# A change to a kernel

A Trainium2 kernel in raw Bass. Each change is traced through the code before it is run; then its result is given, and at the end why.

## The inputs

From the reference program:

~~~python
kernel_name = 'mk_gnn_preln_d1_gnn_r8_2a7d73'
_drawn_inputs = setup_inputs
def setup_inputs(seed: int=0):
    np.random.seed(seed)
    _w = jnp.asarray
    def _rec_inputs():
        import jax
        import jax.numpy as jnp
        _gk = jax.random.key(seed)
        x = -0.0001006 + 1 * jax.random.normal(jax.random.fold_in(_gk, 1), (12500, 96), jnp.float32)
        src = jax.random.randint(jax.random.fold_in(_gk, 2), (400000,), 0, 12500, jnp.int32)
        dst = jnp.minimum((12500 * jax.random.uniform(jax.random.fold_in(_gk, 3), (400000,)) ** 2.0).astype(jnp.int32), 99999)
        _o = jnp.argsort(dst, stable=True)
        src = src[_o]
        dst = dst[_o]
        edge_attr_32 = 0.000196303 + 1.00016 * jax.random.normal(jax.random.fold_in(_gk, 11), (400000, 32), jnp.float32)
        return (x, src, dst, edge_attr_32)
    x, src, dst, edge_attr_32 = _rec_inputs()
    def _L0_gnn_setup():
        import jax, jax.numpy as jnp
        import numpy as np
        N, E = (6250, 100000)
        DIN = DOUT = 96
        DE = 32
        def _egnn_conv(x, src, dst, edge_attr, W_msg, W_edge, W_root, b):
            msg = x[src] @ W_msg + edge_attr @ W_edge
            agg = jax.ops.segment_max(msg, dst, num_segments=x.shape[0])
            agg = jnp.where(jnp.isneginf(agg), 0.0, agg)
            return agg + x @ W_root + b
        key = jax.random.key(seed)
        ks = jax.random.split(key, 10)
        rn = lambda k, sh, sc: jax.random.normal(k, sh, jnp.float32) * sc
        return {'X': rn(ks[0], (N, DIN), 1.0), 'edge_index': jax.random.randint(ks[1], (2, E), 0, N, jnp.int32), 'edge_attr': rn(ks[2], (E, DE), 1.0), 'W1_msg': rn(ks[3], (DIN, DOUT), DIN ** (-0.5)), 'W1_edge': rn(ks[4], (DE, DOUT), DE ** (-0.5)), 'W1_root': rn(ks[5], (DIN, DOUT), DIN ** (-0.5)), 'b1': jnp.zeros((DOUT,), jnp.float32), 'W2_msg': rn(ks[6], (DOUT, DOUT), DOUT ** (-0.5)), 'W2_edge': rn(ks[7], (DE, DOUT), DE ** (-0.5)), 'W2_root': rn(ks[8], (DOUT, DOUT), DOUT ** (-0.5)), 'b2': jnp.zeros((DOUT,), jnp.float32)}
    _L0_gnn_all = _L0_gnn_setup()
    _L0_gnn_in = {k: v for k, v in _L0_gnn_all.items() if k in ('W1_msg', 'W1_edge', 'W1_root', 'b1', 'W2_msg', 'W2_edge', 'W2_root', 'b2')}
    del _L0_gnn_all
    return {'x': x, 'src': src, 'dst': dst, 'edge_attr_32': edge_attr_32, 'L0_gnn_W1_msg': _L0_gnn_in['W1_msg'], 'L0_gnn_W1_edge': _L0_gnn_in['W1_edge'], 'L0_gnn_W1_root': _L0_gnn_in['W1_root'], 'L0_gnn_b1': _L0_gnn_in['b1'], 'L0_gnn_W2_msg': _L0_gnn_in['W2_msg'], 'L0_gnn_W2_edge': _L0_gnn_in['W2_edge'], 'L0_gnn_W2_root': _L0_gnn_in['W2_root'], 'L0_gnn_b2': _L0_gnn_in['b2']}
def setup_inputs(seed=0):
    import zlib
    import numpy as np
    out = dict(_drawn_inputs(seed))
    spreads = {'L0_gnn_b1': (0.0, 0.295), 'L0_gnn_b2': (0.0, 0.429)}
    factors = {}
    for name, (base, spread) in spreads.items():
        noise = np.random.default_rng([zlib.crc32(name.encode()), seed]).standard_normal(out[name].shape)
        drawn = base * np.exp(spread * noise) if base else spread * noise
        out[name] = jnp.asarray(drawn.astype(out[name].dtype))
    for name, factor in factors.items():
        out[name] = (out[name] * factor).astype(out[name].dtype)
    return out
~~~

## The kernel

This version passes the check below. Parts that the changes do not touch are left out, as marked.

~~~python
from contextlib import ExitStack
import numpy as np
import concourse.bass as bass
from concourse import mybir
from concourse.alu_op_type import AluOpType as ALU
F32 = mybir.dt.float32
BF16 = mybir.dt.bfloat16
I32 = mybir.dt.int32
ACT = mybir.ActivationFunctionType
AX = mybir.AxisListType
P = 128
N, D = 12500, 96
E, DE = 400000, 32
EPS = 1e-5
SLOPE = 0.01
LOW = -3.0e38
NP = 125
NODES = N // NP
GT = 10
NG = NODES // GT
TP_BANKS = [4, 4, 2]
HALVES = 2
HT = GT // HALVES
EPP = E // P
T = 25
RING = 5
# ... lines 27 to 33 stand in the diff
ROWS = E + 2 * P
def wait_slot(engine, semaphore, count):
# ... lines 36 to 45 stand in the diff
            return ctx.enter_context(nc.sbuf_tensor(name, shape, dt))
        def ps(name):
            return ctx.enter_context(nc.psum_tensor(name, [P, 512], F32))
        def sem(name):
            return ctx.enter_context(nc.semaphore(name))
# ... lines 51 to 57 stand in the diff
            return a.rearrange("(p q j) f -> p q (j f)", p=NP, q=NG)
        def by_chunk(a):
            return a.rearrange("(p k t) f -> p k (t f)", p=P, t=T)
        src_chunks = src.rearrange("(p k t) -> p k t", p=P, t=T)
        dst_rows = dst.rearrange("(p e) -> p e", p=P)
        attr_chunks = by_chunk(edge_attr)
        run_chunks = by_chunk(run_rows[0:E, :])
        end_groups = end_rows.rearrange("p (q j) -> p q j", q=NG)
# ... lines 66 to 76 stand in the diff
        node_j = sb("node_j", [P, EPP], BF16)
        hot = sb("hot", [P, T * (NP + NODES) + 1], BF16)
        hot_p = hot[:, 0:T * NP].rearrange("p (t n) -> p t n", n=NP)
        hot_j = hot[:, T * NP + 1:T * (NP + NODES) + 1].rearrange("p (t n) -> p t n", n=NODES)
        rows = sb("rows", [P, RING, T * D])
        run = sb("run", [P, RING, T * D])
# ... lines 83 to 98 stand in the diff
        hist_before = sb("hist_before", [NP, 1])
        ends = sb("ends", [NP, NODES])
        some = sb("some", [NP, NODES])
        ends_i = sb("ends_i", [NP, NODES], I32)
        edge_ids = sb("edge_ids", [P, 4], I32)
# ... lines 104 to 108 left out
        carry = sb("carry", [D, 1 + P])
        seam_rows = sb("seam_rows", [P, D])
        seam_max = sb("seam_max", [P, D])
# ... lines 112 to 118 stand in the diff
        blocks_loaded, consts_made, dst_loaded = sem("blocks_loaded"), sem("consts_made"), sem("dst_loaded")
# ... lines 120 to 127 stand in the diff
                s.name = name
                s.loaded = sems(name + "_loaded", 2)
# ... lines 130 to 141 stand in the diff
            def __init__(s, name):
                s.name = name
                s.attr_loaded, s.ids_loaded = sems(name + "_attr_loaded", RING), sems(name + "_ids_loaded", RING)
                s.gathered, s.stored = sems(name + "_gathered", RING), sems(name + "_stored", RING)
                s.turned = sem(name + "_turned")
# ... lines 147 to 153 stand in the diff
                s.last_turned, s.carried, s.carry_turned = (
                    sem(name + "_last_turned"), sem(name + "_carried"), sem(name + "_carry_turned"))
        def apart(engine):
            engine.sem_inc(waits_met, 1)
        norm, mid, fin = NodePhase("norm"), NodePhase("mid"), NodePhase("fin")
# ... lines 159 to 161 left out
        def _(sp):
            x_groups = by_group(x)
            def norm_loads(it):
                for b in range(2):
                    wait_slot(sp, norm.turned, NT * (2 * it + b - 1))
                    sp.dma_start(node_in[:, b, :], x_groups[:, 2 * it + b, :]).then_inc(norm.loaded[b], 16)
# ... lines 168 to 170 left out
            def edge_loads(ph, i, c):
                wait_slot(sp, ph.gathered[c], 16 * T * i)
                sp.dma_start(ids[:, c, :], src_chunks[:, RING * i + c, :]).then_inc(ph.ids_loaded[c], 16)
                wait_slot(sp, ph.turned, 2 * (RING * (i - 1) + c + 1))
                sp.dma_start(attr[:, c, :], attr_chunks[:, RING * i + c, :]).then_inc(ph.attr_loaded[c], 16)
            def edge_store(ph, i, c):
                sp.wait_ge(ph.columns, T * (RING * i + c + 1))
                sp.dma_start(run_chunks[:, RING * i + c, :], run[:, c, :]).then_inc(ph.stored[c], 16)
            def edge_pass(ph):
                for c in range(RING):
                    edge_loads(ph, 0, c)
                with sp.Fori(1, STEPS) as i:
                    for c in range(RING):
                        edge_loads(ph, i, c)
                        edge_store(ph, i - 1, c)
# ... lines 186 to 200 stand in the diff
            edge_pass(edges[0])
            sp.wait_ge(ends_ready, 1)
            sp.dma_start(end_rows, ends_i[:, :]).then_inc(ends_stored, 16)
            sp.wait_ge(ends_stored, 16)
            for b in range(2):
                sp.wait_ge(norm.stored[b], 16 * NG)
            node_loads(mid, 0, False)
            edge_pass(edges[1])
            for b in range(2):
                sp.wait_ge(mid.stored[b], 16 * NG)
            node_loads(fin, 1, True)
            for b in range(2):
                sp.wait_ge(fin.stored[b], 8 * NG)
        @block.gpsimd
        def _(pool):
            pool.memset(ident[:, :], 0.0).then_inc(iotas, 1)
            pool.memset(before[:, :], 1.0).then_inc(iotas, 1)
            pool.iota(iota_i[:, :], [[1, P]], base=0, channel_multiplier=0).then_inc(iotas, 1)
# ... lines 219 to 224 left out
            def gather_edges(ph, table, tables_stored):
                for b in range(2):
                    pool.wait_ge(tables_stored[b], 16 * NG)
                def step(i):
                    for c in range(RING):
                        pool.wait_ge(ph.ids_loaded[c], 16 * (i + 1))
                        wait_slot(pool, ph.msg_ready, NQ * (RING * (i - 1) + c + 1))
                        apart(pool)
                        for t in range(T):
                            pool.indirect_dma_start(
                                out=rows[:, c, t * D:(t + 1) * D], out_offset=None, in_=table,
                                in_offset=bass.IndirectOffsetOnAxis(ap=ids[:, c, t:t + 1], axis=0),
                            ).then_inc(ph.gathered[c], 16)
# ... lines 238 to 252 left out
            def gather_nodes(ph, freed, per_group):
                def step(it):
                    for b in range(2):
                        pool.wait_ge(ph.ids_loaded[b], 16 * (it + 1))
                        wait_slot(pool, freed, per_group * (2 * it + b - 1))
                        apart(pool)
                        for j in range(GT):
                            pool.indirect_dma_start(
                                out=node_in[:, b, j * D:(j + 1) * D], out_offset=None, in_=run_rows,
                                in_offset=bass.IndirectOffsetOnAxis(ap=end_ids[:, b, j:j + 1], axis=0),
                            ).then_inc(ph.gathered[b], 16)
# ... lines 264 to 268 left out
            gather_nodes(mid, mid.turned, NT)
            gather_edges(edges[1], msg_table[1], mid.stored)
            mend_seams(edges[1])
# ... lines 272 to 302 stand in the diff
                        k = RING * i + c
                        pe.wait_ge(ph.attr_loaded[c], 16 * (i + 1))
                        wait_slot(pe, ph.copied, 3 * k)
                        for g, (t, n) in enumerate(QUADS):
                            into = turn_a if g < 4 else turn_b
                            tr = pe.transpose(into[0:n * DE, (g % 4) * P:(g % 4 + 1) * P],
                                              attr[:, c, t * DE:(t + n) * DE], ident[:, :])
                            if g in (3, NQ - 1):
                                tr.then_inc(ph.turned, 1)
                        if layer == 0:
                            pe.wait_ge(hot_made, k + 1)
                            wait_slot(pe, hist_added, k)
                            for t in range(T):
                                mm = pe.matmul(spare_bank[0:NP, 0:NODES], hot_p[:, t, :], hot_j[:, t, :],
                                               start=(t == 0), stop=(t == T - 1))
                            mm.then_inc(hist_done, 1)
# ... lines 319 to 325 stand in the diff
                            mm = pe.matmul(to, ident[:, :], rows[:, c, t * D:(t + n) * D], start=False, stop=True)
                            mm.then_inc(ph.msg_ready, 1)
                step(0)
                with pe.Fori(1, STEPS) as i:
                    step(i)
            def turn_seams(ph):
                pe.wait_ge(ph.columns, EPP)
                pe.transpose(turn_a[0:D, 0:P], run[:, RING - 1, (T - 1) * D:T * D], ident[:, :]).then_inc(ph.last_turned, 1)
                pe.wait_ge(ph.carried, 1)
# ... lines 335 to 344 stand in the diff
            pe.wait_ge(consts_made, 2)
            edge_pass(edges[0], 0)
            pe.wait_ge(ends_counted, 1)
# ... lines 348 to 423 stand in the diff
                        act.wait_ge(ph.turned, 2 * k + 2)
                        act.copy(attr_t[:, c, 4 * P:(NQ - 1) * P], turn_b[:, 0:(NQ - 5) * P]).then_inc(ph.copied, 1)
                        act.copy(attr_t[0:DE, c, (NQ - 1) * P:NQ * P], turn_b[0:DE, (NQ - 5) * P:(NQ - 4) * P]
                                 ).then_inc(ph.copied, 1)
# ... lines 428 to 442 stand in the diff
            def own(ins):
                ins.then_inc(vec, 1)
                done[0] += 1
                dve.wait_ge(vec, done[0])
            dve.memset(seam_max[:, :], 0.0).then_inc(zeros_made, 1)
# ... lines 448 to 521 stand in the diff
                own(dve.tensor_copy(dst_f, dst_i))
                dve.tensor_tensor(penalty[:, 1:EPP], dst_f[:, 1:EPP], dst_f[:, 0:EPP - 1], ALU.not_equal)
                own(dve.tensor_scalar(tmp_f, dst_f, edge_f[:, 0:1], None, ALU.is_equal))
# ... lines 525 to 531 left out
                first, last, prev, nxt = (edge_f[:, n:n + 1] for n in range(4))
                length, open_, ends_here, at = (seam[:, n:n + 1] for n in range(4))
                differs, spare, shift, part = (seam[:, n:n + 1] for n in range(4, 8))
# ... lines 535 to 549 left out
                dve.tensor_copy(seam_pen[:, :], differs.to_broadcast([P, D])).then_inc(consts_made, 1)
                dve.memset(hist[:, :], 0.0)
                dve.memset(carry[:, 0:1], LOW)
# ... lines 553 to 571 stand in the diff
                        wait_slot(dve, ph.stored[c], 16 * i)
                        for t in range(T):
# ... lines 574 to 585 stand in the diff
                            dve.tensor_tensor(hist[:, :], hist[:, :], spare_bank[0:NP, 0:NODES], ALU.add
                                              ).then_inc(hist_added, 1)
                step(0)
                with dve.Fori(1, STEPS) as i:
                    step(i)
            def mend_seams(ph):
                dve.wait_ge(ph.last_turned, 1)
                dve.tensor_tensor_scan(carry[:, 1:1 + P], seam_pen_t[:, :], turn_a[0:D, 0:P], LOW,
                                       ALU.add, ALU.max).then_inc(ph.carried, 1)
                dve.wait_ge(ph.carry_turned, 1)
                dve.wait_ge(ph.seam_gathered, 16)
                dve.tensor_tensor(seam_max[:, :], seam_rows[:, :], turn_b[:, 0:D], ALU.max).then_inc(ph.seam_maxed, 1)
            def count_ends():
                dve.wait_ge(hist_added, STEPS * RING)
                dve.tensor_reduce(hist_sum[:, :], hist[:, :], AX.X, ALU.add).then_inc(ends_counted, 1)
# ... lines 601 to 603 left out
                own(dve.tensor_tensor_scan(ends[:, :], some[:, :], hist[:, :], hist_before[:, 0:1],
                                           ALU.mult, ALU.add))
                dve.tensor_scalar(ends[:, :], ends[:, :], -1.0 - ZERO, None, ALU.add)
# ... lines 607 to 625 stand in the diff
    import concourse.bacc as bacc
    from concourse.bass_utils import run_bass_kernel_spmd
    nc = bacc.Bacc("TRN2", target_bir_lowering=False, num_devices=1)
    arrays, aps = {}, {}
    for name in INPUTS:
        a = np.ascontiguousarray(inputs[name])
        arrays[f"in_{name}"] = a
        aps[name] = nc.dram_tensor(f"in_{name}", a.shape, mybir.dt.from_np(a.dtype), kind="ExternalInput").ap()
    out = nc.dram_tensor("out", (N, D), F32, kind="ExternalOutput").ap()
    layer = lambda what: [aps[f"L0_gnn_{what.format(n)}"] for n in (1, 2)]
# ... lines 636 to 639 left out
~~~

## The check

Each version is built for the chip and then run in the instruction-level simulator with its race detector on. The run must end, and the outputs must be finite and agree with the reference within bounds. A version can fail by a data race, a semaphore race, a deadlock, NaN or inf, wrong values, a read of memory that it has not written, or a refusal by the build. The simulator fills memory that was never written with NaN and refuses most reads of bytes that still belong to an earlier tile. The race detector takes semaphore waits and drains, with what follows from them, as order. Queue order serves between TensorE's matmuls and transposes, except in the row-tile case below; on another engine it does not order a compute instruction's write after an earlier compute instruction's read, whatever the distance. It also counts as data races, when nothing orders them, two engines on one PSUM bank and 32-partition quadrant, reads included; two matmuls from different row tiles of one tiling mode into one bank and quadrant; and two Pool instructions in which different Q7 cores both read or both write the same 16 partitions, the cores being counted from each operand's start partition. A wait on an engine's compute instruction covers its earlier compute instructions. Most reads of SBUF or PSUM bytes last written under another tensor's name are refused, padding included.

## Change 1, to the kernel above

~~~diff
--- before.py
+++ after.py
@@ -27,7 +27,7 @@
 STEPS = EPP // (T * RING)
 QUADS = [(4 * g, min(4, T - 4 * g)) for g in range((T + 3) // 4)]
 NQ = len(QUADS)
-BANKS = 5
+BANK_OF = [0, 1, 2, 3, 0, 1, 2]
 NT = len(TP_BANKS)
 SPARE = E
 ZERO = E + P
@@ -36,10 +36,10 @@
     if not isinstance(count, int) or count > 0:
         engine.wait_ge(semaphore, count)
 def freed_columns(g):
-    last = g - BANKS if g >= BANKS else g - BANKS + NQ
-    return min(4 * (last + 1), T) - (0 if g >= BANKS else T)
+    last = max(h for h in range(g - NQ, g) if BANK_OF[h % NQ] == BANK_OF[g])
+    return min(4 * (last + 1), T) if last >= 0 else min(4 * (last + NQ + 1), T) - T
 assert NP * NODES == N and NG * GT == NODES and sum(TP_BANKS) == GT
-assert P * EPP == E and STEPS * RING * T == EPP and (RING * NQ) % BANKS == 0 and T % 4 == 1
+assert P * EPP == E and STEPS * RING * T == EPP and len(BANK_OF) == NQ and T % 4 == 1
 def build(nc, x, src, dst, edge_attr, w_msg, w_edge, w_root, bias, out):
     with ExitStack() as ctx:
         def sb(name, shape, dt=F32):
@@ -51,7 +51,7 @@
         def sems(name, n):
             return [sem(f"{name}{i}") for i in range(n)]
         msg_table = [nc.dram_tensor(f"msg_table{l}", (N, D), F32).ap() for l in range(2)]
-        root_table = [nc.dram_tensor(f"root_table{l}", (N, D), F32).ap() for l in range(2)]
+        turned_rows = [nc.dram_tensor(f"turned_rows{l}", (NG, D, GT * NP), F32).ap() for l in range(2)]
         run_rows = nc.dram_tensor("run_rows", (ROWS, D), F32).ap()
         end_rows = nc.dram_tensor("end_rows", (NP, NODES), I32).ap()
         def by_group(a):
@@ -66,11 +66,12 @@
         ident = sb("ident", [P, P])
         before = sb("before", [P, P])
         iota_i = sb("iota_i", [P, P], I32)
-        iota_b = sb("iota_b", [P, P], BF16)
         part_i = sb("part_i", [P, 1], I32)
-        w_node = [sb(f"w_node{l}", [D, 2 * D]) for l in range(2)]
+        w_msgs = [sb(f"w_msg{l}", [D, D]) for l in range(2)]
+        w_roots = [sb(f"w_root{l}", [D, D]) for l in range(2)]
         w_blocks = [sb(f"w_blocks{l}", [P, 4 * D]) for l in range(2)]
-        bias_rep = [sb(f"bias_rep{l}", [NP, D]) for l in range(2)]
+        biases = [sb(f"bias{l}", [1, HT * D]) for l in range(2)]
+        ones = sb("ones", [1, NP])
         eps = sb("eps", [P, 1])
         penalty = sb("penalty", [P, EPP])
         node_p = sb("node_p", [P, EPP], BF16)
@@ -83,16 +84,15 @@
         attr = sb("attr", [P, RING, T * DE])
         attr_t = sb("attr_t", [P, RING, NQ * P])
         ids = sb("ids", [P, RING, T], I32)
-        pen = sb("pen", [P, T])
+        pen = sb("pen", [P, RING, T])
         node_in = sb("node_in", [NP, 2, GT * D])
-        root_in = sb("root_in", [NP, 2, GT * D])
         msg_out = sb("msg_out", [NP, 2, GT * D])
-        root_out = sb("root_out", [NP, 2, GT * D])
-        node_t = hot[0:D, 0:2 * GT * NP].bitcast(F32)
+        root_t = sb("root_t", [D, 2, GT * NP])
+        node_t = hot[0:D, 0:4 * GT * NP].bitcast(F32).rearrange("p (b n) -> p b n", b=2)
         end_ids = sb("end_ids", [NP, 2, GT], I32)
         stats = sb("stats", [NP, GT, 6])
-        moments = sb("moments", [NP, GT, 2])
-        std = sb("std", [NP, GT])
+        moments = sb("moments", [NP, 2, GT, 2])
+        std = sb("std", [NP, 2, GT])
         rstd = sb("rstd", [NP, GT])
         hist = sb("hist", [NP, NODES])
         hist_sum = sb("hist_sum", [NP, 1])
@@ -112,7 +112,8 @@
         dst_i = run[:, 0:2, :].rearrange("p c n -> p (c n)")[:, 0:EPP].bitcast(I32)
         dst_f = run[:, 2:4, :].rearrange("p c n -> p (c n)")[:, 0:EPP]
         tmp_f = run[:, 2:5, :].rearrange("p c n -> p (c n)")[:, EPP:2 * EPP]
-        bank = [ps(f"bank{i}") for i in range(BANKS)]
+        bank = [ps(f"bank{i}") for i in range(max(BANK_OF) + 1)]
+        iota_bank = ps("iota_bank")
         turn_a, turn_b, spare_bank = ps("turn_a"), ps("turn_b"), ps("spare_bank")
         turn = [turn_a, turn_b, spare_bank]
         iotas, w_loaded, blocks_zero = sem("iotas"), sem("w_loaded"), sem("blocks_zero")
@@ -120,8 +121,11 @@
         zero_stored, zeros_made = sem("zero_stored"), sem("zeros_made")
         waits_met = sem("waits_met")
         vec = sem("vec")
+        rstd_made = sem("rstd_made")
+        x_loaded = sems("x_loaded", 2)
         seam_turned, ends_counted, ends_ready, ends_stored = (
             sem("seam_turned"), sem("ends_counted"), sem("ends_ready"), sem("ends_stored"))
+        ones_made = sem("ones_made")
         hot_made, hist_done, hist_added = sem("hot_made"), sem("hist_done"), sem("hist_added")
         class NodePhase:
             def __init__(s, name):
@@ -130,12 +134,13 @@
                 s.ids_loaded = sems(name + "_ids_loaded", 2)
                 s.gathered = sems(name + "_gathered", 2)
                 s.ready = sem(name + "_ready")
-                s.root_used = sem(name + "_root_used")
                 s.var_ready, s.std_ready = sem(name + "_var_ready"), sem(name + "_std_ready")
                 s.turned = sem(name + "_turned")
                 s.copied = sem(name + "_copied")
                 s.product = sem(name + "_product")
-                s.msg_made, s.root_made = sem(name + "_msg_made"), sem(name + "_root_made")
+                s.msg_made = sem(name + "_msg_made")
+                s.root_ready = sem(name + "_root_ready")
+                s.summed = sem(name + "_summed")
                 s.stored = sems(name + "_stored", 2)
                 s.own = sem(name + "_own")
         class EdgePhase:
@@ -147,7 +152,6 @@
                 s.copied = sem(name + "_copied")
                 s.msg_ready = sem(name + "_msg_ready")
                 s.columns = sem(name + "_columns")
-                s.own = sem(name + "_own")
                 s.pen_ready = sem(name + "_pen_ready")
                 s.seam_gathered, s.seam_maxed = sem(name + "_seam_gathered"), sem(name + "_seam_maxed")
                 s.seam_stored = sem(name + "_seam_stored")
@@ -186,15 +190,16 @@
                 for c in range(RING):
                     edge_store(ph, STEPS - 1, c)
             def node_loads(ph, layer, with_x):
-                groups = by_group(root_table[layer])
                 def loads(it):
                     for b in range(2):
+                        q = 2 * it + b
                         wait_slot(sp, ph.gathered[b], 16 * GT * it)
-                        sp.dma_start(end_ids[:, b, :], end_groups[:, 2 * it + b, :]).then_inc(ph.ids_loaded[b], 16)
-                        wait_slot(sp, ph.root_used, 2 * it + b - 1)
-                        sp.dma_start(root_in[:, b, :], groups[:, 2 * it + b, :]).then_inc(ph.loaded[b], 16)
+                        sp.dma_start(end_ids[:, b, :], end_groups[:, q, :]).then_inc(ph.ids_loaded[b], 16)
+                        wait_slot(sp, ph.root_ready, HALVES * (q - 1))
+                        sp.dma_start(root_t[:, b, :], turned_rows[layer][q, :, :]).then_inc(ph.loaded[b], 16)
                         if with_x:
-                            sp.dma_start(msg_out[:, b, :], x_groups[:, 2 * it + b, :]).then_inc(ph.loaded[b], 16)
+                            wait_slot(sp, ph.stored[b], 16 * it)
+                            sp.dma_start(msg_out[:, b, :], x_groups[:, q, :]).then_inc(x_loaded[b], 16)
                 loads(0)
                 with sp.Fori(1, NG // 2) as it:
                     loads(it)
@@ -272,31 +277,78 @@
             gather_nodes(fin, fin.ready, 1)
         @block.tensor
         def _(pe):
-            def transform(ph, layer):
-                def step(it):
-                    for b in range(2):
-                        q = 2 * it + b
-                        pe.wait_ge(ph.ready, q + 1)
-                        wait_slot(pe, ph.copied, NT * q)
-                        j = 0
-                        for n, tiles in enumerate(TP_BANKS):
-                            for s in range(tiles):
-                                tr = pe.transpose(turn[n][0:D, s * NP:(s + 1) * NP],
-                                                  node_in[:, b, j * D:(j + 1) * D], ident[0:NP, 0:NP])
-                                j += 1
-                            tr.then_inc(ph.turned, 1)
-                        pe.wait_ge(ph.copied, NT * (q + 1))
-                        wait_slot(pe, ph.msg_made, HALVES * q)
-                        wait_slot(pe, ph.root_made, HALVES * q)
-                        for n in range(2 * HALVES):
-                            for s in range(HT):
-                                j = n // 2 * HT + s
-                                mm = pe.matmul(bank[n][0:NP, s * D:(s + 1) * D], node_t[:, j * NP:(j + 1) * NP],
-                                               w_node[layer][:, (n % 2) * D:(n % 2 + 1) * D], start=True, stop=True)
-                            mm.then_inc(ph.product, 1)
-                step(0)
+            def turn_group(ph, it, b):
+                q = 2 * it + b
+                pe.wait_ge(ph.ready, q + 1)
+                wait_slot(pe, ph.copied, NT * q)
+                j = 0
+                for n, tiles in enumerate(TP_BANKS):
+                    for s in range(tiles):
+                        tr = pe.transpose(turn[n][0:D, s * NP:(s + 1) * NP],
+                                          node_in[:, b, j * D:(j + 1) * D], ident[0:NP, 0:NP])
+                        j += 1
+                    tr.then_inc(ph.turned, 1)
+            def msg_group(ph, layer, it, b):
+                q = 2 * it + b
+                pe.wait_ge(ph.copied, NT * (q + 1))
+                for h in range(HALVES):
+                    wait_slot(pe, ph.msg_made, HALVES * (q - 1) + h + 1)
+                    for s in range(HT):
+                        j = h * HT + s
+                        mm = pe.matmul(bank[h][0:NP, s * D:(s + 1) * D], node_t[:, b, j * NP:(j + 1) * NP],
+                                       w_msgs[layer][:, :], start=True, stop=True)
+                    mm.then_inc(ph.product, 1)
+            def root_group(ph, layer, it, b):
+                q = 2 * it + b
+                pe.wait_ge(ph.loaded[b], 16 * (it + 1))
+                for h in range(HALVES):
+                    wait_slot(pe, ph.summed, HALVES * (q - 1) + h + 1)
+                    to = bank[2 + h]
+                    pe.matmul(to[0:NP, 0:HT * D], ones[:, :], biases[layer][:, :], start=True, stop=False,
+                              skip_group_check=True)
+                    for s in range(HT):
+                        j = h * HT + s
+                        mm = pe.matmul(to[0:NP, s * D:(s + 1) * D], root_t[:, b, j * NP:(j + 1) * NP],
+                                       w_roots[layer][:, :], start=False, stop=(s == HT - 1),
+                                       skip_group_check=True)
+                    mm.then_inc(ph.root_ready, 1)
+            def norm_pass():
+                def step(it):
+                    turn_group(norm, it, 1)
+                    msg_group(norm, 0, it, 0)
+                    turn_group(norm, it + 1, 0)
+                    msg_group(norm, 0, it, 1)
+                turn_group(norm, 0, 0)
+                step(0)
+                with pe.Fori(1, NG // 2 - 1) as it:
+                    step(it)
+                turn_group(norm, NG // 2 - 1, 1)
+                msg_group(norm, 0, NG // 2 - 1, 0)
+                msg_group(norm, 0, NG // 2 - 1, 1)
+            def mid_pass():
+                def step(it):
+                    turn_group(mid, it, 0)
+                    root_group(mid, 0, it, 1)
+                    msg_group(mid, 1, it, 0)
+                    turn_group(mid, it, 1)
+                    root_group(mid, 0, it + 1, 0)
+                    msg_group(mid, 1, it, 1)
+                root_group(mid, 0, 0, 0)
+                step(0)
+                with pe.Fori(1, NG // 2 - 1) as it:
+                    step(it)
+                last = NG // 2 - 1
+                turn_group(mid, last, 0)
+                root_group(mid, 0, last, 1)
+                msg_group(mid, 1, last, 0)
+                turn_group(mid, last, 1)
+                msg_group(mid, 1, last, 1)
+            def fin_pass():
+                for b in range(2):
+                    root_group(fin, 1, 0, b)
                 with pe.Fori(1, NG // 2) as it:
-                    step(it)
+                    for b in range(2):
+                        root_group(fin, 1, it, b)
             def edge_pass(ph, layer):
                 def step(i):
                     for c in range(RING):
@@ -319,7 +371,7 @@
                         pe.wait_ge(ph.copied, 3 * (k + 1))
                         pe.wait_ge(ph.gathered[c], 16 * T * (i + 1))
                         for g, (t, n) in enumerate(QUADS):
-                            to = bank[(NQ * c + g) % BANKS][:, 0:n * D]
+                            to = bank[BANK_OF[g]][:, 0:n * D]
                             wait_slot(pe, ph.columns, T * k + freed_columns(g))
                             pe.matmul(to, attr_t[0:n * DE, c, g * P:(g + 1) * P], w_blocks[layer][0:n * DE, 0:n * D],
                                       start=True, stop=False)
@@ -335,10 +387,9 @@
                 pe.transpose(turn_b[:, 0:D], carry[:, 0:P], ident[0:D, 0:D]).then_inc(ph.carry_turned, 1)
             pe.wait_ge(iotas, 6)
             pe.wait_ge(w_loaded, 16 * 6)
-            transform(norm, 0)
+            norm_pass()
             pe.wait_ge(blocks_loaded, 16 * 8)
             pe.wait_ge(norm.msg_made, HALVES * NG)
-            pe.wait_ge(norm.root_made, HALVES * NG)
             pe.wait_ge(consts_made, 1)
             pe.transpose(turn_a[0:D, 0:P], seam_pen[:, :], ident[:, :]).then_inc(seam_turned, 1)
             pe.wait_ge(seam_turned, 1)
@@ -348,76 +399,92 @@
             pe.matmul(spare_bank[0:NP, 0:1], before[0:NP, 0:NP], hist_sum[:, :], start=True, stop=True
                       ).then_inc(ends_counted, 1)
             turn_seams(edges[0])
-            transform(mid, 1)
+            pe.wait_ge(ones_made, 1)
+            mid_pass()
             pe.wait_ge(mid.msg_made, HALVES * NG)
-            pe.wait_ge(mid.root_made, HALVES * NG)
             edge_pass(edges[1], 1)
             turn_seams(edges[1])
+            fin_pass()
         @block.scalar
         def _(act):
             for l in range(2):
-                act.dma_start(w_node[l][:, 0:D], w_msg[l]).then_inc(w_loaded, 16)
-                act.dma_start(w_node[l][:, D:2 * D], w_root[l]).then_inc(w_loaded, 16)
-                act.dma_start(bias_rep[l][:, :], bias[l].partition_broadcast(NP)).then_inc(w_loaded, 16)
-            act.dma_start(dst_i, dst_rows).then_inc(dst_loaded, 16)
-            act.wait_ge(zeros_made, 2)
-            with nc.allow_non_contiguous_dma(reason="one column, once"):
-                act.dma_start(edge_ids[:, 0:1], dst_rows[:, 0:1]).then_inc(dst_loaded, 16)
-                act.dma_start(edge_ids[:, 1:2], dst_rows[:, EPP - 1:EPP]).then_inc(dst_loaded, 16)
-                act.dma_start(edge_ids[1:P, 2:3], dst_rows[0:P - 1, EPP - 1:EPP]).then_inc(dst_loaded, 16)
-                act.dma_start(edge_ids[0:P - 1, 3:4], dst_rows[1:P, 0:1]).then_inc(dst_loaded, 16)
-            for z in range(2):
-                act.dma_start(run_rows[E + z * P:E + (z + 1) * P, :], seam_max[:, :]).then_inc(zero_stored, 16)
-            act.wait_ge(blocks_zero, 2)
-            for l in range(2):
-                for g in range(4):
-                    act.dma_start(w_blocks[l][g * DE:(g + 1) * DE, g * D:(g + 1) * D], w_edge[l]
-                                  ).then_inc(blocks_loaded, 16)
-            def deviation(q):
-                act.wait_ge(norm.var_ready, q + 1)
-                act.activation(std[:, :], moments[:, :, 1], ACT.Sqrt, bias=eps[0:NP, :]).then_inc(norm.std_ready, 1)
-            def tables(ph, msgs, roots, it, b):
+                act.dma_start(w_msgs[l][:, :], w_msg[l]).then_inc(w_loaded, 16)
+                act.dma_start(w_roots[l][:, :], w_root[l]).then_inc(w_loaded, 16)
+                act.dma_start(biases[l].rearrange("a (s f) -> a s f", s=HT),
+                              bias[l].unsqueeze(0).unsqueeze(0).to_broadcast([1, HT, D])).then_inc(w_loaded, 16)
+            def edge_setup():
+                act.dma_start(dst_i, dst_rows).then_inc(dst_loaded, 16)
+                act.wait_ge(zeros_made, 2)
+                with nc.allow_non_contiguous_dma(reason="one column, once"):
+                    act.dma_start(edge_ids[:, 0:1], dst_rows[:, 0:1]).then_inc(dst_loaded, 16)
+                    act.dma_start(edge_ids[:, 1:2], dst_rows[:, EPP - 1:EPP]).then_inc(dst_loaded, 16)
+                    act.dma_start(edge_ids[1:P, 2:3], dst_rows[0:P - 1, EPP - 1:EPP]).then_inc(dst_loaded, 16)
+                    act.dma_start(edge_ids[0:P - 1, 3:4], dst_rows[1:P, 0:1]).then_inc(dst_loaded, 16)
+                for z in range(2):
+                    act.dma_start(run_rows[E + z * P:E + (z + 1) * P, :], seam_max[:, :]).then_inc(zero_stored, 16)
+                act.wait_ge(blocks_zero, 2)
+                for l in range(2):
+                    for g in range(4):
+                        act.dma_start(w_blocks[l][g * DE:(g + 1) * DE, g * D:(g + 1) * D], w_edge[l]
+                                      ).then_inc(blocks_loaded, 16)
+            def deviation(it, b):
+                act.wait_ge(norm.var_ready, 2 * it + b + 1)
+                act.activation(std[:, b, :], moments[:, b, :, 1], ACT.Sqrt, bias=eps[0:NP, :]
+                               ).then_inc(norm.std_ready, 1)
+            def tables(ph, layer, it, b):
                 q = 2 * it + b
-                wait_slot(act, ph.product, 2 * HALVES * q)
+                wait_slot(act, ph.stored[b], 32 * it)
                 at = 0
                 for n, tiles in enumerate(TP_BANKS):
                     act.wait_ge(ph.turned, NT * q + n + 1)
-                    act.copy(node_t[:, at * NP:(at + tiles) * NP], turn[n][0:D, 0:tiles * NP]
-                             ).then_inc(ph.copied, 1)
+                    act.activation(node_t[:, b, at * NP:(at + tiles) * NP], turn[n][0:D, 0:tiles * NP],
+                                   ACT.Relu if ph is norm else ACT.Copy).then_inc(ph.copied, 1)
                     at += tiles
-                wait_slot(act, ph.stored[b], 32 * it)
                 for h in range(HALVES):
-                    act.wait_ge(ph.product, 2 * HALVES * q + 2 * h + 1)
-                    act.copy(msg_out[:, b, h * HT * D:(h + 1) * HT * D], bank[2 * h][0:NP, 0:HT * D]
+                    act.wait_ge(ph.product, HALVES * q + h + 1)
+                    act.copy(msg_out[:, b, h * HT * D:(h + 1) * HT * D], bank[h][0:NP, 0:HT * D]
                              ).then_inc(ph.msg_made, 1)
                 act.wait_ge(ph.msg_made, HALVES * (q + 1))
-                act.dma_start(msgs[:, q, :], msg_out[:, b, :]).then_inc(ph.stored[b], 16)
-                act.wait_ge(ph.root_made, HALVES * (q + 1))
-                act.dma_start(roots[:, q, :], root_out[:, b, :]).then_inc(ph.stored[b], 16)
-            def transform(ph, layer):
-                groups = ph, by_group(msg_table[layer]), by_group(root_table[layer])
-                if ph is norm:
-                    def step(it):
-                        for b in range(2):
-                            deviation(2 * it + b + 1)
-                            tables(*groups, it, b)
-                    deviation(0)
-                    step(0)
-                    with act.Fori(1, NG // 2 - 1) as it:
-                        step(it)
-                    deviation(NG - 1)
-                    tables(*groups, NG // 2 - 1, 0)
-                    tables(*groups, NG // 2 - 1, 1)
-                    return
-                for b in range(2):
-                    tables(*groups, 0, b)
+                act.dma_start(by_group(msg_table[layer])[:, q, :], msg_out[:, b, :]).then_inc(ph.stored[b], 16)
+                act.wait_ge(ph.copied, NT * (q + 1))
+                act.dma_start(turned_rows[layer][q, :, :], node_t[:, b, :]).then_inc(ph.stored[b], 16)
+            def norm_pass():
+                def step(it):
+                    deviation(it, 1)
+                    tables(norm, 0, it, 0)
+                    deviation(it + 1, 0)
+                    tables(norm, 0, it, 1)
+                deviation(0, 0)
+                step(0)
+                edge_setup()
+                with act.Fori(1, NG // 2 - 1) as it:
+                    step(it)
+                last = NG // 2 - 1
+                deviation(last, 1)
+                tables(norm, 0, last, 0)
+                tables(norm, 0, last, 1)
+            def mid_pass():
+                def step(it):
+                    for b in range(2):
+                        tables(mid, 1, it, b)
+                step(0)
                 with act.Fori(1, NG // 2) as it:
-                    for b in range(2):
-                        tables(*groups, it, b)
+                    step(it)
+            def fin_pass():
+                outs = by_group(out)
+                def step(it):
+                    for b in range(2):
+                        act.wait_ge(fin.ready, 2 * it + b + 1)
+                        act.dma_start(outs[:, 2 * it + b, :], msg_out[:, b, :]).then_inc(fin.stored[b], 16)
+                step(0)
+                with act.Fori(1, NG // 2) as it:
+                    step(it)
             def edge_pass(ph):
                 def step(i):
                     for c in range(RING):
                         k = RING * i + c
+                        wait_slot(act, ph.columns, T * (k - RING + 1))
+                        act.copy(pen[:, c, :], penalty[:, bass.ds(T * k, T)]).then_inc(ph.pen_ready, 1)
                         wait_slot(act, ph.msg_ready, NQ * (k - RING + 1))
                         act.wait_ge(ph.turned, 2 * k + 1)
                         act.copy(attr_t[:, c, 0:4 * P], turn_a[:, 0:4 * P]).then_inc(ph.copied, 1)
@@ -428,15 +495,12 @@
                 step(0)
                 with act.Fori(1, STEPS) as i:
                     step(i)
-            transform(norm, 0)
+            norm_pass()
+            act.wait_ge(consts_made, 1)
             edge_pass(edges[0])
-            transform(mid, 1)
+            mid_pass()
             edge_pass(edges[1])
-            outs = by_group(out)
-            with act.Fori(0, NG // 2) as it:
-                for b in range(2):
-                    act.wait_ge(fin.ready, 2 * it + b + 1)
-                    act.dma_start(outs[:, 2 * it + b, :], root_out[:, b, :]).then_inc(fin.stored[b], 16)
+            fin_pass()
         @block.vector
         def _(dve):
             done = [0]
@@ -448,74 +512,74 @@
             dve.memset(edge_ids[:, :], -1).then_inc(zeros_made, 1)
             for l in range(2):
                 dve.memset(w_blocks[l][:, :], 0.0).then_inc(blocks_zero, 1)
+            dve.memset(ones[:, :], 1.0).then_inc(ones_made, 1)
             own(dve.memset(eps[:, :], EPS))
-            def normed(it, b):
+            def moments_of(it, b):
                 q = 2 * it + b
-                o = 3 * q
                 dve.wait_ge(norm.loaded[b], 16 * (it + 1))
+                wait_slot(dve, norm.var_ready, q)
                 for j in range(GT):
                     ins = dve.bn_stats(stats[:, j, :], node_in[:, b, j * D:(j + 1) * D])
                 ins.then_inc(norm.own, 1)
-                dve.wait_ge(norm.own, o + 1)
+                dve.wait_ge(norm.own, q + 1)
                 apart(dve)
                 for j in range(GT):
-                    ins = dve.bn_aggr(moments[:, j, :], stats[:, j, :])
+                    ins = dve.bn_aggr(moments[:, b, j, :], stats[:, j, :])
                 ins.then_inc(norm.var_ready, 1)
+            def normed(it, b):
+                q = 2 * it + b
                 dve.wait_ge(norm.std_ready, q + 1)
-                dve.reciprocal(rstd[:, :], std[:, :]).then_inc(norm.own, 1)
-                dve.wait_ge(norm.own, o + 2)
+                dve.reciprocal(rstd[:, :], std[:, b, :]).then_inc(rstd_made, 1)
+                dve.wait_ge(rstd_made, q + 1)
                 for j in range(GT):
                     one = node_in[:, b, j * D:(j + 1) * D]
-                    ins = dve.tensor_scalar(one, one, moments[:, j, 0:1], rstd[:, j:j + 1], ALU.subtract, ALU.mult)
-                ins.then_inc(norm.own, 1)
-                dve.wait_ge(norm.own, o + 3)
-                dve.tensor_scalar(node_in[:, b, :], node_in[:, b, :], 0.0, None, ALU.max).then_inc(norm.ready, 1)
-            def combined(ph, it, b):
+                    ins = dve.tensor_scalar(one, one, moments[:, b, j, 0:1], rstd[:, j:j + 1],
+                                            ALU.subtract, ALU.mult)
+                ins.then_inc(norm.ready, 1)
+            def norm_pass():
+                def step(it):
+                    moments_of(it, 1)
+                    normed(it, 0)
+                    moments_of(it + 1, 0)
+                    normed(it, 1)
+                moments_of(0, 0)
+                step(0)
+                with dve.Fori(1, NG // 2 - 1) as it:
+                    step(it)
+                moments_of(NG // 2 - 1, 1)
+                normed(NG // 2 - 1, 0)
+                normed(NG // 2 - 1, 1)
+            def activated(ph, it, b):
                 q = 2 * it + b
-                dve.wait_ge(ph.loaded[b], (32 if ph is fin else 16) * (it + 1))
                 dve.wait_ge(ph.gathered[b], 16 * GT * (it + 1))
-                dve.tensor_tensor(root_in[:, b, :], node_in[:, b, :], root_in[:, b, :], ALU.add).then_inc(ph.own, 1)
-                dve.wait_ge(ph.own, (2 if ph is fin else 1) * q + 1)
-                if ph is mid:
-                    dve.scalar_tensor_tensor(out=node_in[:, b, :], in0=root_in[:, b, :], scalar=SLOPE,
-                                             in1=root_in[:, b, :], op0=ALU.mult, op1=ALU.max
-                                             ).then_inc(ph.ready, 1)
-                    dve.wait_ge(ph.ready, q + 1)
-                    dve.sem_inc(ph.root_used, 1)
-                    return
-                dve.scalar_tensor_tensor(out=root_in[:, b, :], in0=root_in[:, b, :], scalar=SLOPE,
-                                         in1=root_in[:, b, :], op0=ALU.mult, op1=ALU.max).then_inc(ph.own, 1)
-                dve.wait_ge(ph.own, 2 * q + 2)
-                wait_slot(dve, ph.stored[b], 16 * it)
-                dve.tensor_tensor(root_out[:, b, :], root_in[:, b, :], msg_out[:, b, :], ALU.add
-                                  ).then_inc(ph.ready, 1)
-                dve.wait_ge(ph.ready, q + 1)
-                dve.sem_inc(ph.root_used, 1)
-            def rooted(ph, layer, it, b):
-                q = 2 * it + b
-                wait_slot(dve, ph.stored[b], 32 * it)
                 for h in range(HALVES):
-                    dve.wait_ge(ph.product, 2 * HALVES * q + 2 * h + 2)
-                    dve.tensor_tensor(root_out[:, b, h * HT * D:(h + 1) * HT * D].rearrange("p (s f) -> p s f", s=HT),
-                                      bank[2 * h + 1][0:NP, 0:HT * D].rearrange("p (s f) -> p s f", s=HT),
-                                      bias_rep[layer][:, :].unsqueeze(1).to_broadcast([NP, HT, D]), ALU.add
-                                      ).then_inc(ph.root_made, 1)
-            def transform(ph, layer, make):
-                def step(it):
-                    make(it, 1)
-                    rooted(ph, layer, it, 0)
-                    make(it + 1, 0)
-                    rooted(ph, layer, it, 1)
-                make(0, 0)
-                step(0)
-                with dve.Fori(1, NG // 2 - 1) as it:
-                    step(it)
-                make(NG // 2 - 1, 1)
-                rooted(ph, layer, NG // 2 - 1, 0)
-                rooted(ph, layer, NG // 2 - 1, 1)
+                    dve.wait_ge(ph.root_ready, HALVES * q + h + 1)
+                    part = node_in[:, b, h * HT * D:(h + 1) * HT * D]
+                    dve.tensor_tensor(part, part, bank[2 + h][0:NP, 0:HT * D], ALU.add).then_inc(ph.summed, 1)
+                dve.wait_ge(ph.summed, HALVES * (q + 1))
+                dve.scalar_tensor_tensor(out=node_in[:, b, :], in0=node_in[:, b, :], scalar=SLOPE,
+                                         in1=node_in[:, b, :], op0=ALU.mult, op1=ALU.max
+                                         ).then_inc(ph.ready if ph is mid else ph.own, 1)
+            def mid_pass():
+                for b in range(2):
+                    activated(mid, 0, b)
+                with dve.Fori(1, NG // 2) as it:
+                    for b in range(2):
+                        activated(mid, it, b)
+            def fin_pass():
+                def step(it):
+                    for b in range(2):
+                        activated(fin, it, b)
+                        dve.wait_ge(fin.own, 2 * it + b + 1)
+                        dve.wait_ge(x_loaded[b], 16 * (it + 1))
+                        dve.tensor_tensor(msg_out[:, b, :], msg_out[:, b, :], node_in[:, b, :], ALU.add
+                                          ).then_inc(fin.ready, 1)
+                step(0)
+                with dve.Fori(1, NG // 2) as it:
+                    step(it)
             def prepare_edges():
                 dve.wait_ge(iotas, 6)
-                dve.tensor_copy(iota_b[:, :], iota_i[:, :])
+                dve.tensor_copy(iota_bank[:, 0:P], iota_i[:, :])
                 dve.wait_ge(dst_loaded, 16 * 5)
                 dve.memset(penalty[:, 0:1], 0.0)
                 dve.tensor_copy(edge_f[:, :], edge_ids[:, :])
@@ -553,19 +617,20 @@
                 dve.wait_ge(seam_turned, 1)
                 dve.tensor_copy(seam_pen_t[:, :], turn_a[0:D, 0:P]).then_inc(consts_made, 1)
             def edge_pass(ph, layer):
+                if layer == 0:
+                    for b in range(2):
+                        dve.wait_ge(norm.stored[b], 16 * NG)
                 own(dve.memset(run[:, RING - 1, (T - 1) * D:T * D], LOW))
                 def step(i):
                     for c in range(RING):
                         k = RING * i + c
-                        wait_slot(dve, ph.columns, T * k)
-                        dve.tensor_copy(pen[:, :], penalty[:, bass.ds(T * k, T)]).then_inc(ph.pen_ready, 1)
                         if layer == 0:
                             wait_slot(dve, hist_done, k)
                             dve.tensor_tensor(
-                                hot_p, iota_b[:, 0:NP].unsqueeze(1).to_broadcast([P, T, NP]),
+                                hot_p, iota_bank[:, 0:NP].unsqueeze(1).to_broadcast([P, T, NP]),
                                 node_p[:, bass.ds(T * k, T)].unsqueeze(2).to_broadcast([P, T, NP]), ALU.is_equal)
                             dve.tensor_tensor(
-                                hot_j, iota_b[:, 0:NODES].unsqueeze(1).to_broadcast([P, T, NODES]),
+                                hot_j, iota_bank[:, 0:NODES].unsqueeze(1).to_broadcast([P, T, NODES]),
                                 node_j[:, bass.ds(T * k, T)].unsqueeze(2).to_broadcast([P, T, NODES]), ALU.is_equal
                             ).then_inc(hot_made, 1)
                         dve.wait_ge(ph.pen_ready, k + 1)
@@ -574,12 +639,11 @@
                             g, s = t // 4, t % 4
                             if s == 0:
                                 dve.wait_ge(ph.msg_ready, NQ * k + g + 1)
-                            if t:
-                                dve.wait_ge(ph.columns, T * k + t)
+                            wait_slot(dve, ph.columns, T * k + t)
                             was = run[:, c, (t - 1) * D:t * D] if t else run[:, (c - 1) % RING, (T - 1) * D:T * D]
                             dve.scalar_tensor_tensor(
-                                out=run[:, c, t * D:(t + 1) * D], in0=was, scalar=pen[:, t:t + 1],
-                                in1=bank[(NQ * c + g) % BANKS][:, s * D:(s + 1) * D], op0=ALU.add, op1=ALU.max
+                                out=run[:, c, t * D:(t + 1) * D], in0=was, scalar=pen[:, c, t:t + 1],
+                                in1=bank[BANK_OF[g]][:, s * D:(s + 1) * D], op0=ALU.add, op1=ALU.max
                             ).then_inc(ph.columns, 1)
                         if layer == 0:
                             dve.wait_ge(hist_done, k + 1)
@@ -607,19 +671,15 @@
                 own(dve.tensor_scalar(some[:, :], hist[:, :], 1.0, None, ALU.min))
                 own(dve.tensor_tensor(ends[:, :], ends[:, :], some[:, :], ALU.mult))
                 dve.tensor_scalar(ends_i[:, :], ends[:, :], float(ZERO), None, ALU.add).then_inc(ends_ready, 1)
-            transform(norm, 0, normed)
+            norm_pass()
             prepare_edges()
             edge_pass(edges[0], 0)
             count_ends()
             mend_seams(edges[0])
-            transform(mid, 1, lambda it, b: combined(mid, it, b))
+            mid_pass()
             edge_pass(edges[1], 1)
             mend_seams(edges[1])
-            for b in range(2):
-                combined(fin, 0, b)
-            with dve.Fori(1, NG // 2) as it:
-                for b in range(2):
-                    combined(fin, it, b)
+            fin_pass()
 INPUTS = ["x", "src", "dst", "edge_attr_32", "L0_gnn_W1_msg", "L0_gnn_W1_edge", "L0_gnn_W1_root", "L0_gnn_b1",
           "L0_gnn_W2_msg", "L0_gnn_W2_edge", "L0_gnn_W2_root", "L0_gnn_b2"]
 def kernel(**inputs):
~~~

### Trace

**Step 1. Hunks, in order.**
- Constants: `BANKS` becomes `BANK_OF` (4 banks), and `freed_columns` is rewritten.
- DRAM: `root_table` becomes `turned_rows` (NG, D, 1250).
- SBUF: `w_node` is split; `bias_rep` becomes `biases` [1, 480] plus `ones`. `pen` gains a ring, `root_t` replaces `root_in` and `root_out`, `node_t` has two slots in `hot`, and `moments` and `std` are doubled. `rstd` stays single.
- PSUM: `iota_bank` is new.
- Semaphores: `rstd_made`, `x_loaded`, `ones_made`, `root_ready` and `summed` are added; `root_used` and `root_made` go.
- SP: `node_loads` loads turned rows.
- PE: `turn_group`, `msg_group` and `root_group`, with new pass orders.
- ACT: the Relu copy, the turned store and the `pen` copy; `edge_setup` moves.
- DVE: `moments_of` is split from `normed`; `activated` is new; the edge pass waits on `norm.stored`.

**Step 2. Space and shapes.** PSUM holds four banks, `iota_bank`, `turn_a`, `turn_b` and `spare_bank`: eight. `hot` has 25·225+1 = 5626 bf16 columns, `node_t` takes 5000, and the bitcast gives 2500 fp32 = 2·1250. SBUF loses `root_in`, `root_out` (7680 bytes each) and `bias_rep`, and gains `root_t` (10000 bytes), small `pen` slots and 3840 bytes of `biases`. It shrinks.

**Step 3. Edge banks.** For g=0 the range -7..-1 gives last=-3, so the wait is T·k+20-25 = T·k-5, the end of quad 4 of the former chunk. g=1 gives -1, g=2 gives 0, g=3 gives 16-25 = -9, and g=4, 5, 6 give 4, 8, 12. Each is exactly the last reader of that bank. Writer and reader both index `bank[BANK_OF[g]]`.

**Step 4. `pen`.** ACT writes slot c for chunk k after `columns` reaches T·(k-4), the end of chunk k-5, the slot's last reader. DVE waits `pen_ready` k+1. `penalty` is written on DVE before `consts_made` 1, for which ACT waits. At edges[1] the first copy follows ACT's mid pass, which waited on turns behind `mid.ready`, behind DVE's first edge pass. Ordered.

**Step 5. `iota_bank`.** It is a 4-byte write by DVE, and each `tensor_tensor` has one PSUM input. Several `own` waits stand between the copy and its first reader. Only DVE touches the bank.

**Step 6. `node_t` and `msg_out`.** Slot b at q is written after `stored[b]` reaches 32·it, so both stores of q-2 have landed. PE's reads of q-2 were met by ACT's `product` wait. Before DVE writes `hot`, it waits 16·NG = 160 on each `norm.stored`, which is 5 trips of 32. This closes the reuse.

**Step 7. Norm pass, liveness.** PE runs turn 0, turn 1, msg 0, turn 2, msg 1. Turn 1 needs `ready` 2 and `copied` 3. ACT runs deviation 0, deviation 1, tables 0, so its three copies come without msg 0. DVE runs moments 0, moments 1, normed 0, moments 2, normed 1. Moments 2 needs load 2, which needs `turned` 3, from turn 0. No cycle. At the tail, turn 9 waits `ready` 10 and deviation 9 precedes tables 8. It ends.

**Step 8. Mid and fin, liveness.** The load of `root_t` q waits `root_ready` 2(q-1), which is group q-2. PE's root q waits `summed` 2(q-1)+h+1, the same half of group q-1. Mid turns q before root q+2, and SP's load of q+2 needs only root q and gather q. The last trip covers root 9. In fin, `x_loaded` fills `msg_out` after `fin.stored`, and the earlier mid stores were awaited by SP. Consistent counts.

**Step 9. `root_group` legality.** The K=1 bias matmul starts the bank over 480 columns on 125 partitions and sets the bits. The five following matmuls with `start=False` then add. The PE queue orders them.

**Step 10. Norm's single buffers: who orders each rewrite on DVE?** `stats` is rewritten after `wait_slot(dve, norm.var_ready, q)`, so the aggregates of q-1 are done. `moments[:, b]` at q follows `norm.loaded[b]`, whose DMA waited on turns through q-2, themselves behind `ready`. `std[:, b]` on ACT follows `var_ready` q+1, which carries the same chain.

`rstd` has one slot. `normed(q)` writes it with `dve.reciprocal(rstd[:, :], std[:, b, :])`, and the ten `tensor_scalar` of `normed(q-1)` read `rstd[:, j:j + 1]`. The waits in front of the write are only `dve.wait_ge(norm.std_ready, q + 1)` and whatever stood between the two calls.

- q=1: `moments_of(1, 0)` stands between. It waits `loaded[0]` 32, the DMA waited `turned` 3, turn 0 waited `ready` 1, and `ready` 1 is signalled by the last reader of normed 0. Ordered.
- q=5 (it=2, b=1): moments 6 waits load 6, which waits `turned` 15, that is turns through group 4, so `ready` 5. Ordered.
- q=8: `moments_of(NG // 2 - 1, 1)` is group 9. Its load waits `turned` 24, groups through 7, so `ready` 8. This covers normed 7.
- q=9: the code is `normed(NG // 2 - 1, 0)` followed directly by `normed(NG // 2 - 1, 1)`. No `moments_of` stands between.

Could `std_ready` 10 carry the order for q=9? ACT raises it in `deviation(last, 1)`, which waits `var_ready` 10 only. That comes from moments 9, before normed 8 on DVE. On ACT it stands before `tables(norm, 0, last, 0)`. So likely no.

The wait `rstd_made` 9 inside normed 8 precedes the readers. The wait `rstd_made` 10 comes after the write. Nothing on DVE waits on `norm.ready` 9 before the second reciprocal.

So the readers of group 8 and the reciprocal of group 9 are likely a write after earlier reads on VectorE with queue order alone, which the check does not accept. The bytes are the same 125 × 10 floats. The earlier code had `rooted(..., 0)` and `rooted(..., 1)` after the last make, and each make began with a load wait.

**Step 11. Remaining places.** In `activated`, the in-place add waits for its gather, and the scaled maximum waits `summed` 2(q+1). Gathers into `node_in[b]` wait for turns (mid) or `fin.ready` (fin) of q-2. `ones` is awaited through `ones_made`, `biases` through `w_loaded` 96. The Relu after a positive scaling keeps the reference's maximum with zero.

**Step 12. Weighing.** Liveness, banks and values hold as traced. One ordering hole likely stands: the reuse of `rstd` between the last two `normed` calls. It would not depend on timing, if no chain of waits joins the two accesses. The forecast is a data race on `rstd`, reported at the end of the norm pass.

Verdict before the run: it fails with a data race (chance of passing: 7 in 100).

### Result

The version passed the check.

## Why change 1 passed

A near version failed with a data race:

~~~text
RaceCondition: Single-core race (core 0)
WRITE(hot) without proper synchronization with prior op READ(hot) that updates norm_stored0 to 160, but this WRITE only waited on norm_stored0 >= 128. The prior op is SDMA packets on HWDGE queue of Activation (qActDynamicHW) engines 0,1,2,3,4,5,6,7,8,9,10,11,12,13,14,15 (#38 on engine 0).
Prior Instruction I-4355 : ACT DMACopy wait:S[norm_copied]>=27 out=[dt.float32@turned_rows0_set+960000:[[1250, 96], [1, 1250]]] in=[dt.float32@hot_set:[[2813, 96], [1, 1250]]] queue=qActDynamicHW mode=Copy oob_is_err=True cce_op=AluOpType.bypass single_packet=False ant_dge_precooked=True  update:S[norm_stored0]+=16
[cut]
~~~

From that version to this one (the hunks that bear on the fault; 4 others are left out):

~~~diff
--- before.py
+++ after.py
@@ -623,4 +618,7 @@
                 dve.tensor_copy(seam_pen_t[:, :], turn_a[0:D, 0:P]).then_inc(consts_made, 1)
             def edge_pass(ph, layer):
+                if layer == 0:
+                    for b in range(2):
+                        dve.wait_ge(norm.stored[b], 16 * NG)
                 own(dve.memset(run[:, RING - 1, (T - 1) * D:T * D], LOW))
                 def step(i):
~~~

The risk is `node_t`, which lies inside `hot`. The second store in `tables` now reads `node_t[:, b, :]` by DMA, and DVE later overwrites those bytes through `hot_p` and `hot_j`.

The near version's message names that store. Its `norm_copied>=27` is 3·9 and its offset 960000 is 8·120000, so it is group 8, slot 0, raising `norm_stored0` to 160. The write to `hot` was covered only to 128, which is the `wait_slot(act, ph.stored[b], 32 * it)` of `it` = 4. The overwriter is likely the first one-hot write in DVE's edge pass.

The printed hunk adds exactly the missing wait, under `if layer == 0`: `for b in range(2): dve.wait_ge(norm.stored[b], 16 * NG)`, before DVE's first edge chunk. 16·10 = 160 equals five trips of two stores at 16 each.

The deciding rule, from the Trainium skill's DMA page, is that only the full completion count shows that a DMA has finished. The old kernel stored `root_out` and `msg_out`, not `hot`; its `node_t` was read only by matmuls, covered by the `product` waits in `rooted`.

Layer 1 writes no one-hots, so `if layer == 0` suffices.

The trace in hindsight. Step 6 closed the real risk with the right line and numbers; step 10 made the wrong forecast. It called the `dve.reciprocal(rstd[:, :], std[:, b, :])` of group 9 a data race with `rstd[:, j:j + 1]` in group 8.

What it assumed unchecked is that no chain of waits joins this pair. The run shows no report on it. The stated queue rule does not disagree with the result here.

On the chip, the same-engine hazard that the Trainium skill's VectorE page reports as measured is a read after a write, not this reuse; the page does not say that this reuse is safe. Step 10 applied the stated rule of the check without what follows from the waits, and the 7 in 100 left too little room for a chain it had missed.

To carry over. When a change makes a DMA read a buffer that another phase overwrites, compare the overwriter's wait with the full count of the last store, not with the ring's in-loop wait. Before calling a rewrite on VectorE unordered after a per-partition scalar read, follow what the engine behind the awaited semaphore had itself waited for, through the other engines.
